# A change to a kernel

A Trainium2 kernel in raw Bass. Each change is traced through the code before it is run; then its result is given, and at the end why.

## The inputs

From the reference program:

~~~python
kernel_name = 'mk_seq_postln_d2_jaxref_r8_c75c58'
~~~

The reference program's inputs, by name, type and shape:

~~~text
L0_attn_input_: float32 [2, 2048, 256]
L0_attn_in_proj_w: float32 [2112, 256]
L0_attn_conv1d_weight: float32 [1536, 1, 4]
L0_attn_conv1d_bias: float32 [1536]
L0_attn_z_bias: float32 [512]
L0_attn_D: float32 [64]
L0_attn_out_proj_w: float32 [256, 512]
L0_ffn_w1: float32 [704, 256]
L0_ffn_w2: float32 [704, 256]
L0_ffn_w3: float32 [256, 704]
L1_attn_w_q: float32 [256, 256]
L1_attn_w_k: float32 [256, 256]
L1_attn_w_v: float32 [256, 256]
L1_attn_w_o: float32 [256, 256]
L1_attn_eg_w1: float32 [64, 256]
L1_attn_eg_b1: float32 [64]
L1_attn_eg_w2: float32 [1, 64]
L1_attn_eg_b2: float32 [1]
L1_attn_memory_gate: float32 [16]
L1_attn_fine_memories: float32 [4, 16, 16, 16]
L1_attn_fine_memory_norms: float32 [4, 16, 16]
L1_ffn_Wr: float32 [16, 256]
L1_ffn_bias: float32 [16]
L1_ffn_Wg: float32 [16, 256, 128]
L1_ffn_Wu: float32 [16, 256, 128]
L1_ffn_Wd: float32 [16, 128, 256]
L1_ffn_sWg: float32 [256, 128]
L1_ffn_sWu: float32 [256, 128]
L1_ffn_sWd: float32 [128, 256]
~~~

## The kernel

This version passes the check below. Parts that the changes do not touch are left out, as marked.

~~~python
from contextlib import ExitStack
import concourse.bass as bass
from concourse import mybir
F32 = mybir.dt.float32
F32R = mybir.dt.float32r
BF16 = mybir.dt.bfloat16
I32 = mybir.dt.int32
U32 = mybir.dt.uint32
ALU = mybir.AluOpType
ACT = mybir.ActivationFunctionType
AX = mybir.AxisListType
P = 128
TOKENS, D = 4096, 256
CHUNKS = TOKENS // P
BATCHES = 2
KD = D // P
# ... lines 17 to 21 left out
Q = 64
# ... lines 23 to 25 left out
def wait(engine, sem, value):
    if not isinstance(value, int) or value > 0:
        engine.wait_ge(sem, value)
def inside(i, per, k, end):
    return not isinstance(i, int) or 0 <= per * i + k < end
# ... lines 31 to 33 left out
    def sb(self, name, shape, dt=F32):
        return self.ctx.enter_context(self.nc.sbuf_tensor(f"{self.phase}_{name}", shape, dt))
# ... lines 36 to 65 left out
def steps_phase(nc, ins, keep, scratch):
    with ExitStack() as ctx:
# ... lines 68 to 77 left out
        w_raw = b.sb("w_raw", [P, KD, 2048])
# ... lines 79 to 137 left out
        def _(act):
            act.dma_start(w_raw[:], ins["w_projT"].rearrange("(k p) c -> p k c", p=P)).then_inc(w_in, 16)
# ... lines 140 to 144 left out
            for g in range(NG):
# ... lines 146 to 149 left out
                if g == 0:
                    act.wait_ge(w_in, 80)
                    nc.scalar.activation(keep["w_hi"][:], w_raw[:], ACT.Copy).then_inc(hi_ready, 1)
                    nc.scalar.activation(keep["wo_hi"][:], wo_raw[:], ACT.Copy).then_inc(hi_ready, 1)
        @block.gpsimd
        def _(pool):
# ... lines 156 to 159 left out
            nc.gpsimd.tensor_tensor(keep["w_lo"][:], w_raw[:], keep["w_hi"][:].bitcast(F32), ALU.subtract).then_inc(lo_ready, 1)
# ... lines 161 to 164 left out
        def _(v):
            link = Chain(v, dve_chain)
            v.wait_ge(const_in, 48)
            for g in range(NG):
# ... lines 169 to 191 left out
                link(nc.vector.tensor_tensor(ddg, ddg, d_row[:, None, :].broadcast_to([P, 4, H]), ALU.mult))
# ... lines 193 to 200 left out
def mixer_phase(nc, ins, keep, scratch, u):
    with ExitStack() as ctx:
# ... lines 203 to 268 left out
        def _(sp):
# ... lines 270 to 276 left out
            def body(i):
                for q in range(4):
# ... lines 279 to 286 left out
                    if inside(i, 4, q + 1, CHUNKS):
# ... lines 288 to 290 left out
                        for part in range(3):
                            rows = src[:, :, part, :]
                            for blk in range(2):
                                r = Q + 2 * part + blk
                                sp.dma_start(mov[r:r + 1, k].rearrange("o (h s) -> o h s", s=Q),
                                             rows[:, :, blk * Q:(blk + 1) * Q]).then_inc(parts_in[k], 16)
                            r = 70 + 8 * part
                            sp.dma_start(stat[r:r + 8, k], rows.rearrange("c (g j) z -> (c j) g z", g=G)).then_inc(parts_in[k], 16)
# ... lines 299 to 308 left out
        def _(pe):
            pe.wait_ge(const_in, 16 * 7)
            pe.wait_ge(init, 6)
            def body(i):
                for m in range(16 if not (isinstance(i, int) and i == 8) else 4):
# ... lines 314 to 327 left out
                    if inside(i, 16, m + 10, 128):
# ... lines 329 to 332 left out
                        for t in range(2):
                            cols = slice((2 * p + t) * P, (2 * p + t + 1) * P)
# ... lines 335 to 338 left out
                    if inside(i, 4, q + 1, CHUNKS):
                        slot, t0 = in_group(q + 1)
                        tok = slice(t0, t0 + P)
# ... lines 342 to 405 left out
            def scores(slot, t0, odd):
                rows = slice(64 * odd, 64 * odd + 64)
                for k in range(4):
                    for blk in range(2):
                        toks = slice(t0 + Q * blk, t0 + Q * blk + Q)
                        mm = nc.tensor.matmul(ps_misc[Q * blk:Q * blk + Q, (4 * odd + k) * Q:(4 * odd + k + 1) * Q],
                                              xbc[rows, slot, 4 + k, toks], xbc[rows, slot, 8 + k, toks], start=True, stop=True)
                mm.then_inc(cb_done, 1)
            def from_state(slot, t0, blk):
                toks = slice(t0 + Q * blk, t0 + Q * blk + Q)
                out = ps_off[Q * blk:Q * blk + Q].rearrange("t h p -> t (h p)")
                for k in range(4):
                    mm = nc.tensor.matmul(out[:, k * P:(k + 1) * P], xbc[:, slot, 8 + k, toks],
                                          state[:, k].rearrange("n a c -> n (a c)"), start=True, stop=True)
                mm.then_inc(off_done, 1)
            def to_state(blk):
                rows = slice(Q * blk, Q * blk + Q)
                xd = x_dec[rows].rearrange("t h p -> t (h p)")
                for k in range(4):
                    mm = nc.tensor.matmul(ps_turn[:, k * P:(k + 1) * P], b_tok[rows, k * P:(k + 1) * P],
# ... lines 426 to 429 left out
        def _(act):
            act.wait_ge(init, 6)
            def body(i):
                for m in range(16 if not (isinstance(i, int) and i == 8) else 4):
# ... lines 434 to 462 left out
                    if inside(i, 4, q + 1, CHUNKS):
                        sl = (q + 1) % 2
                        if s == 0:
# ... lines 466 to 471 left out
                            for blk in range(2):
                                rows = slice(Q * blk, Q * blk + Q)
                                nc.scalar.activation(x_blocks[rows, sl, :, blk, :],
                                                     ps_turn[rows].rearrange("t (h p) -> t h p", p=HP), ACT.Copy)\
# ... lines 476 to 498 left out
        def _(v):
# ... lines 500 to 503 left out
            def body(i):
                for m in range(16 if not (isinstance(i, int) and i == 8) else 4):
# ... lines 506 to 508 left out
                    if inside(i, 16, m + 1, 128):
                        sc, sq = (m + 1) // 4, (m + 1) % 4
                        v.wait_ge(exp_done, n + 2)
                        v.wait_ge(cb_ready, 2 * (4 * i + sc) + 2)
                        d4 = decay[:, (m + 1) % 2].rearrange("z g (h s) -> z g h s", s=Q)
                        for t in range(2):
                            g = 2 * sq + t
                            mm = nc.vector.tensor_tensor(d4[:, t], d4[:, t],
                                                         cb[:, sc % 2, g:g + 1, :].broadcast_to([P, 8, Q]), ALU.mult)
# ... lines 518 to 555 left out
                    if inside(i, 4, q + 1, CHUNKS):
                        sl = (q + 1) % 2
                        turned = ps_turn[:].rearrange("t (h p) -> t h p", p=HP)
                        if s == 0:
# ... lines 560 to 562 left out
                            nc.vector.tensor_tensor(x_dec[:], turned, sums[:, sl, 1, :, None].broadcast_to([P, H, HP]),
                                                    ALU.mult).then_inc(xdec_ready, 1)
                            wait(v, yt_done, c)
                            nc.vector.tensor_tensor(y[:, sl], turned, steps[:, sl, 1, :, None].broadcast_to([P, H, HP]),
                                                    ALU.mult).then_inc(du_ready, 1)
                        if s >= 2:
# ... lines 569 to 571 left out
                            for a in range(2):
                                rows = slice(64 * a, 64 * a + 64)
                                st = state[rows, :, a, :].rearrange("n k (h p) -> n k h p", p=HP)
                                el = sums[rows, sl, 2 + blk, :].rearrange("n (k a h) -> n k a h", k=4, a=2)[:, :, a, :, None]
                                nc.vector.tensor_tensor(st, st, el.broadcast_to([64, 4, 8, HP]), ALU.mult).then_inc(state_ready, 1)
                            v.wait_ge(st_done, 2 * (c + 1) + blk + 1)
                            for a in range(2):
                                rows = slice(64 * a, 64 * a + 64)
                                v.wait_ge(state_ready, base + a + 1)
                                new = ps_turn[rows].rearrange("n (k a c) -> n k a c", k=4, a=2)[:, :, a]
                                nc.vector.tensor_tensor(state[rows, :, a, :], state[rows, :, a, :], new, ALU.add).then_inc(state_ready, 1)
                            if blk == 1:
# ... lines 584 to 588 left out
                                nc.vector.tensor_tensor(tmp[:], ps_off[:], sums[:, sl, 0, :, None].broadcast_to([P, H, HP]),
# ... lines 590 to 633 left out
HIDDEN, FT = 704, 6
# ... lines 635 to 640 left out
class Normalizer:
# ... lines 642 to 650 left out
    def rows(self, out, c):
# ... lines 652 to 655 left out
def ffn_phase(nc, ins, u):
    with ExitStack() as ctx:
        b = Buffers(nc, ctx, "ffn")
        ident, ones = b.sb("ident", [P, P]), b.sb("ones", [P, P])
        w_raw = b.sb("w_raw", [P, 3, KD * FT * P])
# ... lines 661 to 682 left out
        def _(sp):
            for k, name in enumerate(("w1T", "w2T")):
                sp.dma_start(w_raw[:, k].rearrange("p (k c) -> p k c", k=KD),
                             ins[name].rearrange("(k p) c -> p k c", p=P)).then_inc(w_in, 16)
            sp.dma_start(w_raw[:, 2].rearrange("p (f c) -> p f c", f=FT),
                         ins["w3T"].rearrange("(f p) c -> p f c", p=P)).then_inc(w_in, 16)
            sp.dma_start(ident[:], ins["identity"]).then_inc(const_in, 16)
            def body(i):
                for k in range(2):
                    for c in range(4):
                        ci = 8 * i + 4 * k + c
                        sp.wait_ge(stat_done, ci + 1)
                        sp.dma_start(u[:, bass.ds(ci, 1), :], row[:, c % 2, None, :]).then_inc(kept[c % 2], 16)
# ... lines 696 to 699 left out
        def _(pe):
# ... lines 701 to 710 left out
            def body(i):
                for k in range(2):
                    g = 2 * i + k
                    pe.wait_ge(x_lo_ready, g + 1)
                    for f in range(FT):
                        wait(pe, h_ready, FT * g + f - 1)
                        cols = slice(f * P, (f + 1) * P)
# ... lines 718 to 724 left out
                    for c in range(4):
# ... lines 726 to 728 left out
                        toks = slice(c * P, (c + 1) * P)
                        for f in range(FT):
                            nc.tensor.matmul(ps_out[:, c % 2, 0:D], h_hi[:, f, toks], w3[:, f], start=(f == 0), stop=False)
                            m = nc.tensor.matmul(ps_out[:, c % 2, 0:D], h_lo[:, f, toks], w3[:, f], start=False, stop=(f == FT - 1))
# ... lines 733 to 761 left out
        def _(v):
            nc.vector.memset(ones[:], 1.0).then_inc(mags_ready, 1)
            v.wait_ge(w_in, 48)
            for k in range(3):
                nc.vector.tensor_reduce(mags[:, k:k + 1], w_raw[:, k], AX.X, ALU.add, apply_absolute_value=True).then_inc(mags_ready, 1)
            norm.scales(v)
            def rows(g, slot):
                for c in range(4):
                    if c == 0:
                        wait(v, turned, g - 1)
                    norm.rows(xn[:, slot, c], 4 * g + c).then_inc(xn_ready, 1)
            def low(g, slot):
                v.wait_ge(x_hi_ready, g + 1)
                nc.vector.tensor_tensor(x_lo[:, slot], ps_turn[:], x_hi[:, slot].bitcast(F32), ALU.subtract).then_inc(x_lo_ready, 1)
            rows(0, 0)
            v.wait_ge(mags_done, 1)
            for t, sign in ((limit, 0.5), (neg_limit, -0.5)):
                nc.vector.tensor_scalar(t[:], ps_out[:, 0, 0:3], sign / (HIDDEN * D), sign * 1e-8, ALU.mult, ALU.add).then_inc(mags_ready, 1)
            v.wait_ge(mags_ready, 6)
            for k in range(3):
                wait(v, quantized, 2 * k)
                nc.vector.tensor_scalar(below[:], w_raw[:, k], neg_limit[:, k:k + 1], None, ALU.is_lt).then_inc(quantized, 1)
                v.wait_ge(quantized, 2 * k + 1)
                nc.vector.scalar_tensor_tensor(w_q[:, k], w_raw[:, k], limit[:, k:k + 1], below[:],
                                               ALU.is_gt, ALU.subtract).then_inc(quantized, 1)
            low(0, 0)
            def h_low(g, f):
                v.wait_ge(h_hi_ready, FT * g + f + 1)
                nc.vector.tensor_tensor(h_lo[:, f], h[:, f % 2], h_hi[:, f].bitcast(F32), ALU.subtract).then_inc(h_lo_ready, 1)
            def body(i):
                for k in range(2):
                    g = 2 * i + k
                    if inside(i, 2, k + 1, NG):
                        rows(g + 1, (k + 1) % 2)
                    for f in range(FT):
                        v.wait_ge(sig_ready, FT * g + f + 1)
                        wait(v, h_lo_ready, FT * g + f - 1)
                        nc.vector.tensor_tensor(h[:, f % 2], ps_up[:, f % 2], sig[:, f % 2], ALU.mult).then_inc(h_ready, 1)
                        if f:
                            h_low(g, f - 1)
                    h_low(g, FT - 1)
                    if inside(i, 2, k + 1, NG):
                        low(g + 1, (k + 1) % 2)
                    for c in range(4):
                        ci = 8 * i + 4 * k + c
                        v.wait_ge(out_done, ci + 1)
                        wait(v, kept[c % 2], 16 * (4 * i + 2 * k + c // 2))
                        nc.vector.tensor_tensor(row[:, c % 2, 0:D], ps_out[:, c % 2, 0:D], xn[:, k, c], ALU.add).then_inc(res_done, 1)
                        v.wait_ge(res_done, ci + 1)
                        nc.vector.bn_stats(bn[:], row[:, c % 2, 0:D]).then_inc(bn_done, 1)
                        v.wait_ge(bn_done, ci + 1)
                        nc.vector.tensor_copy(bn_copy[:], bn[:, 0:1])
                        nc.vector.bn_aggr(row[:, c % 2, D:ROW], bn[:]).then_inc(stat_done, 1)
            run_pairs(v, body)
NH, HD, NM = 16, 16, 4
VW = HD + 1
ATT_EPS = 1e-6
def attention_phase(nc, ins, u):
    with ExitStack() as ctx:
        b = Buffers(nc, ctx, "att")
        ctx.callback(b.clear)
        kept = {
            "phi_q": b.sb("phi_q", [P, NG, 2, 512]),
            "local": b.sb("local", [P, CHUNKS, D]),
            "q_sums": b.sb("q_sums", [P, NG, 2]),
            "w_hi": b.sb("w_hi", [P, KD, D], F32R), "w_lo": b.sb("w_lo", [P, KD, D], F32R),
            "mem": b.sb("mem", [P, 2, NM + 1, 8 * VW]),
            "coef": b.sb("coef", [P, NG // 2, NM + 1, NH]),
            "head_gate": b.sb("head_gate", [P, NH]),
        }
        norm = Normalizer(nc, b, u)
        causal_pass(nc, ins, u, norm, kept)
        memory_weights(nc, ins, kept)
        memory_pass(nc, ins, u, norm, kept)
def causal_pass(nc, ins, u, norm, kept):
    with ExitStack() as ctx:
        b = Buffers(nc, ctx, "causal")
        ident = b.sb("ident", [P, P])
        mask = b.sb("mask", [P, P])
        head_blocks = b.sb("head_blocks", [P, 2, 8 * VW])
        parity = b.sb("parity", [P, 2])
        keep_rows = b.sb("keep_rows", [P, NG // 2 + 1])
        w_raw = b.sb("w_raw", [P, 4, KD, D])
# ... lines 845 to 857 stand in the diff
        red = b.sb("red", [P, 2])
        ps_turn, ps_proj = b.ps("ps_turn", [P, 512]), b.ps("ps_proj", [P, 512])
        ps_sc = b.ps("ps_sc", [P, 4, 2, 2, P])
        ps_num, ps_state = b.ps("ps_num", [P, 512]), b.ps("ps_state", [P, 512])
        (const_in, w_in, w_ready, w_lo_ready, zeroed, xn_ready, turned, x_hi_ready, x_lo_ready, kv_done, kv_read, k_ready, qk_done,
         qk_read, phi_ready, half_ready, sc_done, sc_ready, num_done, num_read, den_ready, st_done, acc_ready, state_ready,
         red_ready, sum_kept) = (b.sem(n) for n in (
            "const_in w_in w_ready w_lo_ready zeroed xn_ready turned x_hi_ready x_lo_ready kv_done kv_read k_ready qk_done "
            "qk_read phi_ready half_ready sc_done sc_ready num_done num_read den_ready st_done acc_ready state_ready "
            "red_ready sum_kept").split())
        phi_kept = [b.sem(f"phi_kept{k}") for k in range(2)]
        ctx.callback(b.clear)
        block = ctx.enter_context(nc.Block())
        def run(engine, body):
            body(-1)
            body(0)
            with engine.Fori(1, NG // 2 - 1) as i:
                body(i)
            body(NG // 2 - 1)
        def next_group(i, j):
            k = j // 4 + 1
            return (2 * i + k, k % 2) if inside(i, 2, k, NG) else (None, None)
        @block.sync
        def _(sp):
            for k, name in enumerate(("wqT", "wkT", "wvT", "woT")):
                sp.dma_start(w_raw[:, k], ins[name].rearrange("(k p) c -> p k c", p=P)).then_inc(w_in, 16)
            for t, name in ((ident, "identity"), (mask, "upper_ones"), (head_blocks, "head_blocks"), (parity, "parity"),
                            (keep_rows, "keep_batches")):
                sp.dma_start(t[:], ins[name]).then_inc(const_in, 16)
            def body(i):
                for j in (1, 5):
                    g, slot = next_group(i, j)
                    if g is not None:
                        sp.wait_ge(phi_ready, 4 * g + 2)
                        sp.dma_start(kept["phi_q"][:, bass.ds(g, 1)], pq[:, slot:slot + 1]).then_inc(phi_kept[slot], 16)
            run(sp, body)
            for k in range(2):
                sp.wait_ge(phi_kept[k], 16 * NG // 2)
        @block.tensor
        def _(pe):
            pe.wait_ge(const_in, 80)
            pe.wait_ge(w_lo_ready, 4)
            def project(out, w0, w1, g_slot, toks=None):
                for k in range(KD):
                    w = (w_hi[:, k, w0:w1], w_lo[:, k, w0:w1])
                    if toks is None:
                        m = product3(nc, out, *w, x_hi[:, g_slot, k], x_lo[:, g_slot, k], k == 0, k == KD - 1)
                    else:
                        m = product3(nc, out, x_hi[:, g_slot, k, toks], x_lo[:, g_slot, k, toks], *w, k == 0, k == KD - 1)
                return m
            def body(i):
                for j in range(8):
                    ci, c = 8 * i + j, j % 4
                    nxt = ((j + 1) // 4) % 2
                    toks = slice(((j + 1) % 4) * P, ((j + 1) % 4 + 1) * P)
                    if inside(i, 8, j + 1, CHUNKS):
                        wait(pe, kv_read, ci + 1)
                        begun = 0 if next_group(i, j)[0] is None else (0, 0, 2, 4)[c]
                        wait(pe, qk_read, 4 * (2 * i + j // 4) + 4 + begun)
                        project(ps_proj[:], D, 3 * D, nxt, toks).then_inc(kv_done, 1)
                    g, slot = next_group(i, j)
                    if g is not None:
                        if c == 0:
                            pe.wait_ge(xn_ready, 4 * g + 4)
                            for k in range(KD):
                                wait(pe, x_lo_ready, 2 * g + k)
                                for t in range(4):
                                    m = nc.tensor.transpose(ps_turn[:, t * P:(t + 1) * P], xn[:, t, k * P:(k + 1) * P], ident[:])
                                m.then_inc(turned, 1)
                        if c in (1, 2):
                            pe.wait_ge(x_lo_ready, 2 * g + 2)
                            if inside(i, 8, j + 1, CHUNKS):
                                wait(pe, kv_read, ci + 2)
                            for t in range(2):
                                n = 2 * (c - 1) + t
# ... lines 933 to 938 stand in the diff
                        wait(pe, num_read, ci)
                        pe.wait_ge(state_ready, ci + 1)
                        pe.wait_ge(k_ready, ci + 1)
                        pe.wait_ge(sc_ready, 4 * (ci + 1))
                        for t in range(2):
                            nc.tensor.matmul(ps_num[:, t * 8 * VW:(t + 1) * 8 * VW], pq[:, now, t, ts],
# ... lines 945 to 951 stand in the diff
                        for t in range(2):
# ... lines 953 to 969 stand in the diff
            act.wait_ge(w_in, 64)
            for k in range(3):
                nc.scalar.activation(w_hi[:, :, k * D:(k + 1) * D], w_raw[:, k], ACT.Copy).then_inc(w_ready, 1)
            nc.scalar.activation(kept["w_hi"][:], w_raw[:, 3], ACT.Copy).then_inc(w_ready, 1)
            act.wait_ge(zeroed, 1)
            def body(i):
                for j in range(8):
                    ci, c = 8 * i + j, j % 4
                    if inside(i, 8, j + 1, CHUNKS):
                        act.wait_ge(kv_done, ci + 2)
                        wait(act, k_ready, ci + 1)
                        wait(act, st_done, ci)
                        nc.scalar.activation(ek[:], ps_proj[:, 0:D], ACT.Exp)
                        nc.scalar.activation(rk[:], ps_proj[:, 0:D], ACT.Relu)
                        nc.scalar.activation(v_tok[:, (j + 1) % 2, :, 0:HD], ps_proj[:, D:2 * D].rearrange("p (h e) -> p h e", e=HD),
                                             ACT.Copy).then_inc(kv_read, 1)
                    g, slot = next_group(i, j)
                    if g is not None:
                        if c == 0:
                            for k in range(KD):
                                act.wait_ge(turned, 2 * g + k + 1)
                                nc.scalar.activation(x_hi[:, slot, k], ps_turn[:], ACT.Copy).then_inc(x_hi_ready, 1)
                        if c in (1, 2):
                            for t in range(2):
                                n = 4 * g + 2 * (c - 1) + t
                                act.wait_ge(qk_done, n + 1)
                                wait(act, phi_ready, n - 1)
                                nc.scalar.activation(e[:, t], ps_proj[:], ACT.Exp)
                                nc.scalar.activation(r[:, t], ps_proj[:], ACT.Relu).then_inc(qk_read, 1)
            run(act, body)
        @block.gpsimd
        def _(pool):
            for k in range(4):
                pool.wait_ge(w_ready, k + 1)
                hi, lo = ((w_hi[:, :, k * D:(k + 1) * D], w_lo[:, :, k * D:(k + 1) * D]) if k < 3 else (kept["w_hi"][:], kept["w_lo"][:]))
                nc.gpsimd.tensor_tensor(lo, w_raw[:, k], hi.bitcast(F32), ALU.subtract).then_inc(w_lo_ready, 1)
            def body(i):
                for j in (1, 5):
                    g, slot = next_group(i, j)
                    if g is not None:
                        wait(pool, sc_done, 4 * (g - 1))
                        for t in range(2):
                            pool.wait_ge(phi_ready, 4 * g + t + 1)
                            for par in range(2):
                                nc.gpsimd.tensor_tensor(pq_half[:, slot, t, par], pq[:, slot, t],
                                                        parity[:, par:par + 1].broadcast_to([P, 512]), ALU.mult).then_inc(half_ready, 1)
            run(pool, body)
        @block.vector
        def _(v):
            nc.vector.memset(v_tok[:], 1.0).then_inc(zeroed, 1)
            nc.vector.memset(acc[:], 0.0).then_inc(zeroed, 1)
            nc.vector.memset(zero[:], 0.0).then_inc(zeroed, 1)
            nc.vector.memset(state[:], 0.0).then_inc(state_ready, 1)
            v.wait_ge(zeroed, 3)
            v.wait_ge(const_in, 80)
            norm.scales(v)
# ... lines 1026 to 1037 stand in the diff
                            wait(v, turned, 2 * g)
                            for t in range(4):
                                norm.rows(xn[:, t], 4 * g + t).then_inc(xn_ready, 1)
                            for k in range(KD):
                                v.wait_ge(x_hi_ready, 2 * g + k + 1)
                                nc.vector.tensor_tensor(x_lo[:, slot, k], ps_turn[:], x_hi[:, slot, k].bitcast(F32), ALU.subtract)\
                                    .then_inc(x_lo_ready, 1)
                        if c in (1, 2):
                            to = (pq, pk)[c - 1]
                            if c == 1:
                                wait(v, num_done, 4 * (g - 1))
                                wait(v, half_ready, 4 * (g - 1))
                                wait(v, phi_kept[slot], 16 * (i + (j // 4 + 1) // 2))
                                wait(v, red_ready, g - 1)
                            for t in range(2):
                                v.wait_ge(qk_read, 4 * g + 2 * (c - 1) + t + 1)
                                nc.vector.scalar_tensor_tensor(to[:, slot, t], e[:, t], 1.0, r[:, t], ALU.min, ALU.add).then_inc(phi_ready, 1)
                        if c == 3:
                            v.wait_ge(phi_ready, 4 * g + 2)
                            wait(v, sum_kept, g)
                            nc.vector.tensor_reduce(red[:], pq[:, slot], AX.X, ALU.add).then_inc(red_ready, 1)
                            v.wait_ge(red_ready, g + 1)
                            nc.vector.tensor_tensor(kept["q_sums"][:, bass.ds(g, 1)].rearrange("p g t -> p (g t)"), red[:], zero[:],
                                                    ALU.add).then_inc(sum_kept, 1)
                    if inside(i, 8, j + 1, CHUNKS):
# ... lines 1063 to 1068 stand in the diff
                        wait(v, state_ready, ci + 1)
                        old = keep_rows[:, bass.ds(i, 1)] if j == 0 else 1.0
                        new = keep_rows[:, bass.ds(i + 1, 1)] if j == 7 else 1.0
                        nc.vector.scalar_tensor_tensor(acc[:], acc[:], old, ps_state[:, 0:W2], ALU.mult, ALU.add).then_inc(acc_ready, 1)
                        v.wait_ge(acc_ready, ci + 1)
                        v.wait_ge(num_done, ci + 1)
                        nc.vector.scalar_tensor_tensor(state[:], acc[:], new, head_blocks[:].rearrange("p t c -> p (t c)"),
                                                       ALU.mult, ALU.mult).then_inc(state_ready, 1)
                        num = ps_num[:, 0:NH * VW].rearrange("p (h e) -> p h e", e=VW)
                        nc.vector.tensor_scalar(den[:], num[:, :, HD], ATT_EPS, None, ALU.max).then_inc(den_ready, 1)
                        v.wait_ge(den_ready, 2 * ci + 1)
                        nc.vector.reciprocal(den[:], den[:]).then_inc(den_ready, 1)
                        v.wait_ge(den_ready, 2 * ci + 2)
                        nc.vector.tensor_tensor(kept["local"][:, bass.ds(ci, 1)].rearrange("p c (h e) -> p (c h) e", e=HD), num[:, :, 0:HD],
                                                den[:, :, None].broadcast_to([P, NH, HD]), ALU.mult).then_inc(num_read, 1)
            run(v, body)
            v.wait_ge(num_read, CHUNKS)
            v.wait_ge(sum_kept, NG)
def memory_weights(nc, ins, kept):
    with ExitStack() as ctx:
        b = Buffers(nc, ctx, "memw")
        mem, coef = kept["mem"], kept["coef"]
        ones = b.sb("ones", [P, P])
        gate_raw = b.sb("gate_raw", [P, NH])
        mean = b.sb("mean", [P, BATCHES, 2])
        mean_rows = b.sb("mean_rows", [P, BATCHES, 2, P])
        norms = b.sb("norms", [P, NM])
        alive = b.sb("alive", [P, NM + 1])
        top, total = b.sb("top", [P, BATCHES * NH]), b.sb("total", [P, BATCHES * NH])
        rel = b.sb("rel", [P, NM, BATCHES * NH])
        ps_rel, ps_norms = b.ps("ps_rel", [P, BATCHES, 2, NM, 8]), b.ps("ps_norms", [P, 512])
        ld, step, pe_done, act_done = b.sem("ld"), b.sem("step"), b.sem("pe_done"), b.sem("act_done")
        ctx.callback(b.clear)
        block = ctx.enter_context(nc.Block())
        mem6 = mem[:].rearrange("p t m (h e) -> p t m h e", e=VW)
        @block.sync
        def _(sp):
            sp.dma_start(mem[:, :, 1:], ins["mem_blocks"]).then_inc(ld, 16)
            sp.dma_start(gate_raw[:], ins["gate_rows"]).then_inc(ld, 16)
        @block.tensor
        def _(pe):
            pe.wait_ge(step, STEPS_READY)
            nc.tensor.matmul(ps_norms[:, 0:NM], ones[:], norms[:], start=True, stop=True).then_inc(pe_done, 1)
            for s in range(BATCHES):
                for t in range(2):
                    m = nc.tensor.matmul(ps_rel[:, s, t].rearrange("p m h -> p (m h)"), mean_rows[:, s, t],
                                         mem6[:, t, 1:, :, HD],
                                         start=True, stop=True)
            m.then_inc(pe_done, 1)
        @block.scalar
        def _(act):
            act.wait_ge(ld, 32)
            nc.scalar.activation(kept["head_gate"][:], gate_raw[:], ACT.Sigmoid)
            act.wait_ge(step, EXP_READY)
            nc.scalar.activation(rel[:], rel[:], ACT.Exp).then_inc(act_done, 1)
        @block.vector
        def _(v):
            link = Chain(v, step)
            v.wait_ge(ld, 32)
            link(nc.vector.memset(ones[:], 1.0))
            link(nc.vector.tensor_tensor(mem[:, :, 0], mem[:, :, 1], mem[:, :, 2], ALU.add))
            link(nc.vector.tensor_tensor(mem[:, :, 0], mem[:, :, 0], mem[:, :, 3], ALU.add))
            link(nc.vector.tensor_tensor(mem[:, :, 0], mem[:, :, 0], mem[:, :, 4], ALU.add))
            for m in range(NM):
                link(nc.vector.tensor_reduce(norms[:, m:m + 1], mem6[:, :, m + 1, :, HD], AX.XY, ALU.add))
            gs = NG // BATCHES
            link(nc.vector.tensor_reduce(mean[:], kept["q_sums"][:].rearrange("p (s g) t -> p s t g", g=gs), AX.X, ALU.add))
            for s in range(BATCHES):
                for t in range(2):
                    link(nc.vector.tensor_scalar(mean_rows[:, s, t], ones[:], mean[:, s, t:t + 1], 1.0 / (TOKENS // BATCHES),
                                                 ALU.mult, ALU.mult))
            assert link.n == STEPS_READY
            v.wait_ge(pe_done, 2)
            link(nc.vector.tensor_scalar(alive[:, 1:], ps_norms[:, 0:NM], ATT_EPS, None, ALU.is_ge))
            link(nc.vector.tensor_reduce(alive[:, 0:1], ps_norms[:, 0:NM], AX.X, ALU.add))
            link(nc.vector.tensor_scalar(alive[:, 0:1], alive[:, 0:1], ATT_EPS, None, ALU.is_ge))
            for m in range(NM):
                link(nc.vector.tensor_copy(rel[:, m].rearrange("p (s t h) -> p s t h", s=BATCHES, t=2), ps_rel[:, :, :, m]))
            link(nc.vector.tensor_tensor(top[:], rel[:, 0], rel[:, 1], ALU.max))
            link(nc.vector.tensor_tensor(top[:], top[:], rel[:, 2], ALU.max))
            link(nc.vector.tensor_tensor(top[:], top[:], rel[:, 3], ALU.max))
            link(nc.vector.tensor_tensor(rel[:], rel[:], top[:, None, :].broadcast_to([P, NM, BATCHES * NH]), ALU.subtract))
# ... lines 1151 to 1156 left out
            link(nc.vector.tensor_tensor(rel[:], rel[:], total[:, None, :].broadcast_to([P, NM, BATCHES * NH]), ALU.mult))
# ... lines 1158 to 1165 left out
def memory_pass(nc, ins, u, norm, kept):
    with ExitStack() as ctx:
# ... lines 1168 to 1225 left out
        def _(pe):
            pe.wait_ge(const_in, 80)
            def body(i):
                for j in range(width(i)):
                    c = 8 * i + j
                    if inside(i, 8, j, CHUNKS):
                        pe.wait_ge(pq_in[j % 2], 16 * (4 * i + j // 2 + 1))
                        wait(pe, prod_ready, 4 * c)
                        for t in range(2):
                            for out, m0, m1 in ((ps_a, 0, 3), (ps_b, 3, 5)):
                                m = nc.tensor.matmul(out[:, t, 0:(m1 - m0) * 8 * VW], pq[:, j % 2, t],
# ... lines 1237 to 1306 left out
        def _(v):
            def body(i):
                for j in range(width(i)):
                    c = 8 * i + j
                    if inside(i, 8, j, CHUNKS):
# ... lines 1312 to 1317 left out
                        src = [(ps_a[:, t, 0:3 * 8 * VW].rearrange("p (m h e) -> p m h e", m=3, e=VW), 0, 3, t) for t in range(2)] + \
                              [(ps_b[:, t, 0:2 * 8 * VW].rearrange("p (m h e) -> p m h e", m=2, e=VW), 3, 5, t) for t in range(2)]
# ... lines 1320 to 1328 left out
                        for ps, m0, m1, t in src:
                            for_all = dn[:, m0:m1, t, :, None].broadcast_to([P, m1 - m0, 8, HD])
                            nc.vector.tensor_tensor(pr[:, m0:m1, t], ps[:, :, :, 0:HD], for_all, ALU.mult).then_inc(prod_ready, 1)
                    if inside(i, 8, j - 2, CHUNKS):
# ... lines 1333 to 1337 left out
                        norm.rows(xn[:], c - 2).then_inc(xn_ready, 1)
                    if inside(i, 8, j - 1, CHUNKS):
# ... lines 1340 to 1350 left out
                        nc.vector.tensor_tensor(mh, mh, kept["head_gate"][:, :, None].broadcast_to([P, NH, HD]), ALU.mult).then_inc(mix_step, 1)
# ... lines 1352 to 1366 left out
def experts_phase(nc, ins, u, out):
    with ExitStack() as ctx:
# ... lines 1369 to 1382 left out
        top, total, chosen = (b.sb(n, [P, 4]) for n in ("top", "total", "chosen"))
# ... lines 1384 to 1437 left out
        def _(pe):
            def body(i, k):
                prev, cur, nxt = exists(i, k)
                g = 2 * i + k
                ns = (k + 1) % 2
                for e in range(E1):
# ... lines 1444 to 1459 left out
                    if (cur if e >= 2 else prev):
# ... lines 1461 to 1464 left out
                        for c in range(4):
                            toks = slice(c * P, (c + 1) * P)
                            for j, (l, r) in enumerate(((h_hi, d_hi), (h_hi, d_lo), (h_lo, d_hi))):
                                m = nc.tensor.matmul(ps_out[:, c], l[:, s, toks], r[:, ee], start=(ee == 0 and c % 2 == 0 and j == 0),
                                                     stop=(ee == E1 - 1 and j == 2), skip_group_check=True)
                        m.then_inc(down_done, 1)
                    if nxt:
# ... lines 1472 to 1484 left out
                        if e == 7:
                            pe.wait_ge(x_lo_ready, 2 * (g + 2))
                            pe.wait_ge(wr_ready, 2)
                            for c in range(4):
                                toks = slice(c * P, (c + 1) * P)
                                for d in range(KD):
                                    m = product3(nc, ps_turn[:, c * E:(c + 1) * E], x_hi[:, ns, d, toks], x_lo[:, ns, d, toks],
# ... lines 1492 to 1498 left out
                    if not (cur or nxt) and e == 1:
# ... lines 1500 to 1502 left out
        def _(act):
# ... lines 1504 to 1509 left out
            def body(i, k):
                prev, cur, nxt = exists(i, k)
                g = 2 * i + k
                ns = (k + 1) % 2
                for e in range(E1):
# ... lines 1515 to 1526 left out
                    if nxt:
# ... lines 1528 to 1536 left out
                    if not (cur or nxt) and e == 0:
# ... lines 1538 to 1572 left out
        def _(v):
# ... lines 1574 to 1578 left out
            def over(t, width):
                return t[:, :, None].broadcast_to([P, 4, width])
            def route(g, part):
                if part == 0:
                    link = Chain(v, route_step, ROUTE * g)
                    lg = ps_turn[:, 0:4 * E].rearrange("p (c e) -> p c e", e=E)
                    link(nc.vector.tensor_tensor(logit[:], lg, r_bias[:, None, :].broadcast_to([P, 4, E]), ALU.add))
                    link(nc.vector.tensor_reduce(top[:], logit[:], AX.X, ALU.max))
                    link(nc.vector.tensor_tensor(rest[:], logit[:], over(top, E), ALU.subtract))
                if part == 1:
                    link = Chain(v, route_step, ROUTE * g + 3)
                    link(nc.vector.tensor_tensor(cand[:], logit[:], over(top, E), ALU.is_equal))
                    link(nc.vector.tensor_tensor(cand[:], cand[:], rank[:, None, :].broadcast_to([P, 4, E]), ALU.mult))
# ... lines 1592 to 1594 left out
                if part == 2:
# ... lines 1596 to 1598 left out
                    link(nc.vector.tensor_tensor(cand[:], cand[:], rank[:, None, :].broadcast_to([P, 4, E]), ALU.mult))
# ... lines 1600 to 1627 left out
            def body(i, k):
                prev, cur, nxt = exists(i, k)
                g = 2 * i + k
                ns = (k + 1) % 2
                for e in range(E1):
# ... lines 1633 to 1665 left out
                    if nxt:
                        if e == 2:
                            for c in range(4):
                                norm.rows(xn[:, ns, c], 4 * (g + 1) + c).then_inc(xn_ready, 1)
# ... lines 1670 to 1677 left out
                    if not (cur or nxt) and e == 9:
# ... lines 1679 to 1685 left out
    after = same & (t[:, None] > t[None, :])
# ... lines 1687 to 1703 left out
def layouts(x):
# ... lines 1705 to 1708 left out
    a = {
        "x": tokens, "xT": c(tokens.T), "w_projT": c(w_in[:2048].T), "w_stepT": c(w_in[2048:].T),
        "d_rows": c(np.broadcast_to(x["L0_attn_D"], (P, H))),
# ... lines 1712 to 1721 left out
    mem = np.zeros((2, 8, HD, NM, 8, VW), np.float32)
# ... lines 1723 to 1727 left out
    a["mem_blocks"] = c(mem.reshape(2, P, NM, 8 * VW).transpose(1, 0, 2, 3))
    a["gate_rows"] = c(np.broadcast_to(x["L1_attn_memory_gate"], (P, NH)))
    a["eg_w1T"], a["eg_w2T"] = c(x["L1_attn_eg_w1"].T), c(x["L1_attn_eg_w2"].T)
    a["eg_b1"] = c(x["L1_attn_eg_b1"].reshape(64, 1))
    a["eg_b2_rows"] = c(np.broadcast_to(x["L1_attn_eg_b2"], (P, 1)))
# ... lines 1733 to 1735 left out
    a["head_blocks"] = c(np.broadcast_to(np.repeat(blocks, VW, 1)[:, None], (P, 2, 8 * VW)))
# ... lines 1737 to 1743 left out
    a["router_T"], a["router_bias"] = c(x["L1_ffn_Wr"].T), c(np.broadcast_to(x["L1_ffn_bias"], (P, E)))
    a["rank"] = c(np.broadcast_to(np.arange(E, 0, -1, dtype=np.float32), (P, E)))
# ... lines 1746 to 1782 left out
~~~

## The check

Each version is built for the chip and then run in the instruction-level simulator with its race detector on. The run must end, and the outputs must be finite and agree with the reference within bounds. A version can fail by a data race, a semaphore race, a deadlock, NaN or inf, wrong values, a read of memory that it has not written, or a refusal by the build. The simulator fills memory that was never written with NaN and refuses most reads of bytes that still belong to an earlier tile. The race detector takes semaphore waits and drains, with what follows from them, as order. Queue order serves between TensorE's matmuls and transposes, except in the row-tile case below; on another engine it does not order a compute instruction's write after an earlier compute instruction's read, whatever the distance. It also counts as data races, when nothing orders them, two engines on one PSUM bank and 32-partition quadrant, reads included; two matmuls from different row tiles of one tiling mode into one bank and quadrant; and two Pool instructions in which different Q7 cores both read or both write the same 16 partitions, the cores being counted from each operand's start partition. A wait on an engine's compute instruction covers its earlier compute instructions. Most reads of SBUF or PSUM bytes last written under another tensor's name are refused, padding included.

## Change 1, to the kernel above

~~~diff
--- before.py
+++ after.py
@@ -845,13 +845,13 @@
         w_hi, w_lo = b.sb("w_hi", [P, KD, 3 * D], F32R), b.sb("w_lo", [P, KD, 3 * D], F32R)
         xn = b.sb("xn", [P, 4, D])
         x_hi, x_lo = b.sb("x_hi", [P, 2, KD, 512], F32R), b.sb("x_lo", [P, 2, KD, 512], F32R)
-        e, r = b.sb("e", [P, 2, 512]), b.sb("r", [P, 2, 512])
+        e, r = (w_raw[:, 2 * k:2 * k + 2].rearrange("p t k c -> p t (k c)") for k in range(2))
         pq, pk = b.sb("pq", [P, 2, 2, 512]), b.sb("pk", [P, 2, 2, 512])
         pq_half = b.sb("pq_half", [P, 2, 2, 2, 512])
         ek, rk = b.sb("ek", [P, D]), b.sb("rk", [P, D])
         k_tok = b.sb("k_tok", [P, 2, D])
         v_tok = b.sb("v_tok", [P, 2, NH, VW])
-        sc = b.sb("sc", [P, 4, 2, 2, P])
+        sc = b.sb("sc", [P, 2, 4, 2, 2, P])
         acc = b.sb("acc", [P, 2 * 8 * VW])
         state = b.sb("state", [P, 2 * 8 * VW])
         den, zero = b.sb("den", [P, NH]), b.sb("zero", [P, 2])
@@ -933,6 +933,17 @@
                                 wait(pe, qk_read, 4 * g + n)
                                 w0 = (c - 1) * D + t * P
                                 project(ps_proj[:], w0, w0 + P, slot).then_inc(qk_done, 1)
+                    if inside(i, 8, j + 1, CHUNKS):
+                        gn = 2 * i + (j + 1) // 4
+                        pe.wait_ge(half_ready, 4 * gn + 4)
+                        pe.wait_ge(phi_ready, 4 * gn + 4)
+                        wait(pe, sc_ready, 4 * (ci + 1))
+                        for t in range(2):
+                            for rt in range(4):
+                                rows = slice(32 * rt, 32 * rt + 32)
+                                m = nc.tensor.matmul(ps_sc[:, rt, t], pk[rows, nxt, t, toks], pq_half[rows, nxt, t, :, toks],
+                                                     start=True, stop=True, tile_position=(32 * rt, 0))
+                        m.then_inc(sc_done, 1)
                     if inside(i, 8, j, CHUNKS):
                         now = (j // 4) % 2
                         ts = slice(c * P, (c + 1) * P)
@@ -945,7 +956,7 @@
                                              state[:, t * 8 * VW:(t + 1) * 8 * VW], start=(t == 0), stop=False, skip_group_check=True)
                         for h in range(NH):
                             t, rt, par = h // 8, (h % 8) // 2, h % 2
-                            m = nc.tensor.matmul(ps_num[:, h * VW:(h + 1) * VW], sc[:, rt, t, par], v_tok[:, j % 2, h],
+                            m = nc.tensor.matmul(ps_num[:, h * VW:(h + 1) * VW], sc[:, j % 2, rt, t, par], v_tok[:, j % 2, h],
                                                  start=False, stop=(h == NH - 1), skip_group_check=True)
                         m.then_inc(num_done, 1)
                         wait(pe, acc_ready, ci)
@@ -953,17 +964,6 @@
                             m = nc.tensor.matmul(ps_state[:, t * 8 * VW:(t + 1) * 8 * VW], k_tok[:, j % 2, t * P:(t + 1) * P],
                                                  v_tok[:, j % 2, 8 * t:8 * t + 8].rearrange("p h e -> p (h e)"), start=True, stop=True)
                         m.then_inc(st_done, 1)
-                    if inside(i, 8, j + 1, CHUNKS):
-                        gn = 2 * i + (j + 1) // 4
-                        pe.wait_ge(half_ready, 4 * gn + 4)
-                        pe.wait_ge(phi_ready, 4 * gn + 4)
-                        wait(pe, sc_ready, 4 * (ci + 1))
-                        for t in range(2):
-                            for rt in range(4):
-                                rows = slice(32 * rt, 32 * rt + 32)
-                                m = nc.tensor.matmul(ps_sc[:, rt, t], pk[rows, nxt, t, toks], pq_half[rows, nxt, t, :, toks],
-                                                     start=True, stop=True, tile_position=(32 * rt, 0))
-                        m.then_inc(sc_done, 1)
             run(pe, body)
         @block.scalar
         def _(act):
@@ -1026,12 +1026,6 @@
             def body(i):
                 for j in range(8):
                     ci, c = 8 * i + j, j % 4
-                    if inside(i, 8, j, CHUNKS):
-                        v.wait_ge(sc_done, ci + 1)
-                        wait(v, num_done, ci)
-                        for rt in range(4):
-                            nc.vector.tensor_tensor(sc[:, rt].rearrange("p t a i -> p (t a) i"), ps_sc[:, rt].rearrange("p t a i -> p (t a) i"),
-                                                    mask[:, None, :].broadcast_to([P, 4, P]), ALU.mult).then_inc(sc_ready, 1)
                     g, slot = next_group(i, j)
                     if g is not None:
                         if c == 0:
@@ -1063,6 +1057,13 @@
                         v.wait_ge(kv_read, ci + 2)
                         wait(v, st_done, ci)
                         nc.vector.scalar_tensor_tensor(k_tok[:, (j + 1) % 2], ek[:], 1.0, rk[:], ALU.min, ALU.add).then_inc(k_ready, 1)
+                    if inside(i, 8, j + 1, CHUNKS):
+                        v.wait_ge(sc_done, ci + 2)
+                        wait(v, num_done, ci)
+                        for rt in range(4):
+                            nc.vector.tensor_tensor(sc[:, (j + 1) % 2, rt].rearrange("p t a i -> p (t a) i"),
+                                                    ps_sc[:, rt].rearrange("p t a i -> p (t a) i"),
+                                                    mask[:, None, :].broadcast_to([P, 4, P]), ALU.mult).then_inc(sc_ready, 1)
                     if inside(i, 8, j, CHUNKS):
                         W2 = 2 * 8 * VW
                         v.wait_ge(st_done, ci + 1)
~~~

### Trace

1. The hunks, in order.
- Hunk 1a: `e`, `r` become views of `w_raw[:, 0:2]` and `w_raw[:, 2:4]`, each [P, 2, 512].
- Hunk 1b: `sc` gains a slot axis, [P, 2, 4, 2, 2, P].
- Hunk 2: the TensorE score block for chunk ci+1 (`ps_sc`, `sc_done`; waits on `half_ready`, `phi_ready`, `sc_ready`) moves ahead of the `ps_num` block.
- Hunk 3: the `ps_num` matmuls read `sc[:, j % 2, ...]`.
- Hunk 4: the old score block goes, with its three waits, all kept in hunk 2.
- Hunk 5: the VectorE masking of chunk ci goes, with `sc_done >= ci + 1` and `num_done >= ci`.
- Hunk 6: masking of chunk ci+1 into `sc[:, (j + 1) % 2]` follows the `k_tok` write.

2. Shapes and space. `w_raw` is [P, 4, 2, 256]; two entries with `(k c)` merged give [P, 2, 512], the old shape. The generator unpacks at once into two views. `sc` grows from 8 KiB to 16 KiB per partition; `e` and `r` free 4 KiB each. The total is unchanged. Both views carry the name `w_raw`, so no read crosses tensor names, and both are fp32 SBUF, legal for ScalarE and VectorE.

3. Do the writes into `e`, `r` overtake the readers of `w_raw`? Readers: four ScalarE copies after `act.wait_ge(w_in, 64)`, four Pool subtracts, each incrementing `w_lo_ready`. The first write is `activation(e[:, t], ...)` in body(-1), j=5, g=0, after `act.wait_ge(qk_done, n + 1)`. TensorE raises `qk_done` only after `pe.wait_ge(w_lo_ready, 4)`. Each Pool subtract k waited `pool.wait_ge(w_ready, k + 1)`, so all four ScalarE copies are also complete. The DMA writes precede through `w_in`. The chain w_in, w_ready, w_lo_ready, qk_done orders every old access before the first overwrite. Later phases use `kept["w_hi"]`, `kept["w_lo"]`, not this `w_raw`.

4. Counts. `inside(i, 8, j + 1, CHUNKS)` is first true at i=-1, j=7 (ci=-1) and last true at ci=30. Scores of chunk n bring `sc_done` to n+1. VectorE at step ci waits `sc_done >= ci + 2`: 1 at ci=-1, 32 at ci=30. Masking chunk n brings `sc_ready` to 4(n+1), total 128. TensorE's last wait, ci=31, is `sc_ready >= 128`, met at VectorE step 30. The counts agree. Body(-1) is a Python integer, so `wait(v, num_done, -1)` and `wait(pe, sc_ready, 0)` are skipped.

5. `ps_sc` reuse. TensorE writes chunk ci+1 after `wait(pe, sc_ready, 4 * (ci + 1))`, meaning all four reads of chunk ci are done. VectorE reads chunk ci+1 after `sc_done >= ci + 2`. Each `rt` slab is 2·2·128 fp32 = 2 KiB, one bank per row tile, so the four row tiles write separate banks. Writer and reader never overlap.

6. `sc` slots. Chunk n is written to slot n%2 (8i is even, so (j+1)%2 at the writer equals j%2 at the reader). The earlier reader of that slot is `ps_num` of chunk n-2. At step ci the writer needs chunk ci-1 done, which is `num_done >= ci`; `wait(v, num_done, ci)` supplies it. Example ci=9: slot 0 gets chunk 10, chunk 8's matmuls gave `num_done` 9. Chunk 9's matmuls read slot 1 meanwhile. The read waits `pe.wait_ge(sc_ready, 4 * (ci + 1))`. Chunks 0 and 1 write slots 0 and 1 before any read of them.

7. Deadlock, middle step ci. TensorE order: kv projection of ci+1, group work, scores ci+1, num ci, state ci. VectorE order: group work, `k_tok` ci+1, mask ci+1, then acc/state/den ci.
- Scores need `sc_ready >= 4(ci+1)`, given at VectorE step ci-1, whose mask needs scores ci and `num_done >= ci-1`, both from earlier TensorE steps.
- Mask ci+1 needs scores ci+1, which do not depend on VectorE step ci except through `phi_ready`, `half_ready`.
- Num ci needs `num_read >= ci`, `state_ready >= ci+1`, `k_ready >= ci+1`, all from VectorE step ci-1.
No cycle here.

8. Group boundaries. At c=3 (ci=3), gn=1 needs `phi_ready >= 8` and `half_ready >= 8`. `phi_ready` 5..6 come at VectorE step 1, 7..8 at step 2. Pool for g=1 waits `sc_done >= 0` (skipped) and `phi_ready` 5, 6. For g=2 it waits `sc_done >= 4`, reached at TensorE step 2. All lie in earlier steps. At c=0, TensorE waits `xn_ready` and `x_lo_ready` from VectorE group work in the same step, which now comes first on VectorE and waits only `turned`, `x_hi_ready`. At c=1,2, `qk_read` n needs `phi_ready >= n-1`, from earlier items. VectorE's `wait(v, num_done, 4 * (g - 1))` at step 4(g-1)+1 asks for chunks finished two steps back. The prologue j=4..7 of body(-1) runs the same chain for g=0 and reaches scores 0 at j=7. Every wait is met.

9. The removed waits at the head of the VectorE step: what did `sc_done >= ci + 1` and `num_done >= ci` cover in the group work?
- `pk[:, slot]` write at c=2, step ci=4(g-1)+2, overwrites group g-2, read by scores up to chunk 4(g-1)-1. VectorE step ci-1 waited `sc_done >= ci+1`, which exceeds that.
- `pq[:, slot]` at c=1 has its own `num_done`, `half_ready`, `phi_kept`, `red_ready` waits.
- `xn` at c=0 has `wait(v, turned, 2 * g)`.
- `k_tok` has `kv_read` and `wait(v, st_done, ci)`.
Nothing is left uncovered.

10. Moved matmuls against their neighbours. Scores read `pk`, `pq_half` after `phi_ready`, `half_ready`. Pool overwrites `pq_half[:, slot]` for g after `sc_done >= 4(g-1)`, chunks 0..4(g-1)-1, the whole of group g-2; the `sc_done` numbering per chunk is unchanged. The row-tiled score matmuls write only `ps_sc` banks; the neighbouring projection writes `ps_proj` and the following group writes `ps_num`. `start=True` on `ps_sc` clears bits only in its own bank, by the Trainium skill, "PSUM — Partial Sum Buffer", so the `ps_num` accumulation is unaffected. Successive score blocks into one bank use the same row tile and are separated by the `sc_ready` wait.

11. VectorE neighbours. The mask follows the `k_tok` write and precedes the `acc` update; it shares no bytes with either. It takes one PSUM input, and `mask` was loaded before `v.wait_ge(const_in, 80)`. Semaphore meaning: `sc_done` has one incrementing engine, `sc_ready` likewise, so each waited value names one instruction.

12. Weighing. No fault was found in counts, slots, banks or space. The riskiest new access is ScalarE's write of `e`, `r` over `w_raw` while Pool's subtracts might still read it; `pe.wait_ge(w_lo_ready, 4)` ahead of every `qk_done` increment closes it. Second is the `sc` slot reuse, closed by `wait(v, num_done, ci)`. The arithmetic is unchanged, so the forecast is a pass.

Verdict before the run: it passes the check (chance of passing: 88 in 100).

### Result

The version passed the check.

## Why change 1 passed

A near version was refused by the build:

~~~text
AssertionError: ran out of SBUF while allocating tensor causal_sc (dt.float32[128, 2, 4, 2, 2, 128]); need 16384B, have 12576B (base=216768, top=229344)
  line 1770, in build_program: attention_phase(nc, ins, u)
  line 833, in attention_phase: causal_pass(nc, ins, u, norm, kept)
  line 854, in causal_pass: sc = b.sb("sc", [P, 2, 4, 2, 2, P])
  line 35, in sb: return self.ctx.enter_context(self.nc.sbuf_tensor(f"{self.phase}_{name}", shape, dt))
~~~

From that version to this one:

~~~diff
--- before.py
+++ after.py
@@ -846,5 +846,5 @@
         xn = b.sb("xn", [P, 4, D])
         x_hi, x_lo = b.sb("x_hi", [P, 2, KD, 512], F32R), b.sb("x_lo", [P, 2, KD, 512], F32R)
-        e, r = b.sb("e", [P, 2, 512]), b.sb("r", [P, 2, 512])
+        e, r = (w_raw[:, 2 * k:2 * k + 2].rearrange("p t k c -> p t (k c)") for k in range(2))
         pq, pk = b.sb("pq", [P, 2, 2, 512]), b.sb("pk", [P, 2, 2, 512])
         pq_half = b.sb("pq_half", [P, 2, 2, 2, 512])
~~~

The one line that differs from the near version bears on two things: SBUF space and the reuse of `w_raw`.

Space: `sc = b.sb("sc", [P, 2, 4, 2, 2, P])` takes 2·4·2·2·128·4 = 16384 B per partition, 8192 B more than before. The near version kept `e` and `r` as tensors of their own, 2·512·4 = 4096 B each, allocated ahead of `sc`. Its build stopped with "need 16384B, have 12576B", short by 3808 B. Making `e`, `r` views of `w_raw` returns 8192 B, so 20768 B are free at `sc`, and 4384 B remain for the later buffers: `acc` and `state` at 1088 B each, `den` 64 B, `zero` and `red` 8 B each, 2256 B before any padding. The rule comes from the message: an allocation must fit below `top`. The old and new versions use the same total.

Reuse: ScalarE now writes `e[:, t]`, `r[:, t]` over weights that ScalarE and Pool read. The write follows `act.wait_ge(qk_done, n + 1)`; TensorE raises `qk_done` only after `pe.wait_ge(w_lo_ready, 4)`; each Pool subtract follows `pool.wait_ge(w_ready, k + 1)`. That order comes from the code. No version without that wait is shown. The second `sc` slot is guarded by `wait(v, num_done, ci)`. The simulator pass does not settle behaviour on the chip.

The trace in hindsight. Steps 2 and 3 decided it: the 8192 B added to `sc` equal the 8192 B freed by `e` and `r`, and `pe.wait_ge(w_lo_ready, 4)` orders the overwrite of `w_raw`. Step 8 says VectorE's work at c=0 "waits only `turned`, `x_hi_ready`"; the body of `norm.rows` is left out, so that claim rested on unseen lines. In the same step, "chunks finished two steps back" recounts correctly: chunk 4(g-1)-1 against step 4(g-1)+1. Step 2 did not show how tight space was; the near version's message puts the margin after `sc` at 4384 B. Step 7 is wrong that scores ci+1 depend on VectorE step ci only through `phi_ready`, `half_ready`: at c=0 they are queued on TensorE behind `pe.wait_ge(xn_ready, 4 * g + 4)` and `wait(pe, x_lo_ready, 2 * g + k)`, which VectorE's group work of the same step supplies; that work stands ahead of the mask on VectorE, so no cycle forms. The run settles the deadlock and race doubts for the simulator only.

To carry over. When a buffer gains a slot and the space is recovered by making scratch tiles views of a weight staging tensor, balance the bytes added against the bytes freed, and follow a semaphore chain from every last reader of the staging tensor to the first overwrite.
